# A change to a kernel

A Trainium2 kernel in raw Bass. Each change is traced through the code before it is run; then its result is given, and at the end why.

## The inputs

From the reference program:

~~~python
kernel_name = 'mk_adj_resnorm_d1_adj_r2_537992'
_drawn_inputs = setup_inputs
def setup_inputs(seed: int=0):
    np.random.seed(seed)
    _w = jnp.asarray
    def _rec_inputs():
        import jax
        import jax.numpy as jnp
        _gk = jax.random.key(seed)
        x = -0.0002422 + 1 * jax.random.normal(jax.random.fold_in(_gk, 1), (128, 128, 512), jnp.float32)
        _a = jax.random.bernoulli(jax.random.fold_in(_gk, 2), 0.125, (128, 128, 128))
        adj = _a.astype(jnp.int32)
        return (x, adj)
    x, adj = _rec_inputs()
    def _L0_gnn_setup():
        import jax, jax.numpy as jnp
        import numpy as np
        IN_DIM = 512
        OUT_DIM = 512
        BATCH = 128
        NUM_OBJS = 100
        key = jax.random.key(seed)
        k1, k2, k3, k4, k5 = jax.random.split(key, 5)
        stdv = 1.0 / np.sqrt(OUT_DIM)
        feature = jax.random.normal(k1, (BATCH, NUM_OBJS, IN_DIM), dtype=jnp.float32)
        graph = jax.random.randint(k2, (BATCH, NUM_OBJS, NUM_OBJS), 0, 2, dtype=jnp.int32)
        weight = jax.random.uniform(k3, (IN_DIM, OUT_DIM), dtype=jnp.float32, minval=-stdv, maxval=stdv)
        wq = jax.random.uniform(k4, (IN_DIM, OUT_DIM), dtype=jnp.float32, minval=-stdv, maxval=stdv)
        wk = jax.random.uniform(k5, (IN_DIM, OUT_DIM), dtype=jnp.float32, minval=-stdv, maxval=stdv)
        return {'feature': feature, 'graph': graph, 'weight': weight, 'wq': wq, 'wk': wk}
    _L0_gnn_all = _L0_gnn_setup()
    _L0_gnn_in = {k: v for k, v in _L0_gnn_all.items() if k in ('weight', 'wq', 'wk')}
    del _L0_gnn_all
    return {'x': x, 'adj': adj, 'L0_gnn_weight': _L0_gnn_in['weight'], 'L0_gnn_wq': _L0_gnn_in['wq'], 'L0_gnn_wk': _L0_gnn_in['wk']}
def setup_inputs(seed=0):
    import zlib
    import numpy as np
    out = dict(_drawn_inputs(seed))
    spreads = {}
    factors = {}
    for name, (base, spread) in spreads.items():
        noise = np.random.default_rng([zlib.crc32(name.encode()), seed]).standard_normal(out[name].shape)
        drawn = base * np.exp(spread * noise) if base else spread * noise
        out[name] = jnp.asarray(drawn.astype(out[name].dtype))
    for name, factor in factors.items():
        out[name] = (out[name] * factor).astype(out[name].dtype)
    return out
~~~

## The kernel

This version passes the check below. Parts that the changes do not touch are left out, as marked.

~~~python
from contextlib import ExitStack
import concourse.bass as bass
from concourse import mybir
F32 = mybir.dt.float32
F32R = mybir.dt.float32r
BF16 = mybir.dt.bfloat16
I32 = mybir.dt.int32
ALU = mybir.AluOpType
ACT = mybir.ActivationFunctionType
AX_X = mybir.AxisListType.X
P = 128
BANK = 512
HALF = 256
EPS = 1e-5
WARM_UP = 16
A11, A12, A22, S1, S2, S3, S4 = range(7)
PRODUCTS = (A11, S2, S1, S3, A12, A22, S4)
NTH = {k: n + 1 for n, k in enumerate(PRODUCTS)}
EACH = len(PRODUCTS)
FIRST = 2
A21 = S4
WHOLE = 8
def graph_attention_layernorm(nc, xt, x, adjt, w, wqt, wkt, out):
    pairs = xt.shape[0]
    nodes, d = x.shape[1], x.shape[2]
    chunks = d // P
    assert nodes == P and d == BANK and chunks == 4 and pairs % 4 == 0 and pairs >= 12
    rounds = pairs // 4
    x_q = x.rearrange("(q b) n d -> q n b d", b=2)
    out_q = out.rearrange("(q b) n d -> q n b d", b=2)
    ctx = ExitStack()
    with ctx:
        def sb(name, shape, dt=F32, to=ctx):
            return to.enter_context(nc.sbuf_tensor(name, shape, dt))
        def sem(name):
            return ctx.enter_context(nc.semaphore(name))
# ... lines 37 to 39 left out
        xo_hi0, xo_lo0 = sb("xo_hi0", [P, 7, 2, HALF], F32R), sb("xo_lo0", [P, 7, 2, HALF], F32R)
# ... lines 41 to 43 left out
        minus_half = sb("minus_half", [P, 2])
        ignored = sb("ignored", [P, 2])
        neg_max, row_sum, row_inv = sb("neg_max", [P, 2]), sb("row_sum", [P, 2]), sb("row_inv", [P, 2])
        x_sum = [sb(f"x_sum{s}", [P, 2]) for s in range(2)]
        neg_mean = [sb(f"neg_mean{s}", [P, 2]) for s in range(2)]
        square_sum = [sb(f"square_sum{s}", [P, 2]) for s in range(2)]
        var_eps = [sb(f"var_eps{s}", [P, 2]) for s in range(2)]
        rstd = [sb(f"rstd{s}", [P, 2]) for s in range(2)]
        offset = [sb(f"offset{s}", [P, 2]) for s in range(2)]
# ... lines 53 to 62 left out
        v_hi = [sb(f"v_hi{s}", [P, 2 * d], F32R) for s in range(2)]
        v_lo = [sb(f"v_lo{s}", [P, 2 * d], F32R) for s in range(2)]
        x_in = [sb(f"x_in{s}", [P, 2, d]) for s in range(2)]
        vt = [sb(f"vt{s}", [P, 3, HALF]) for s in range(2)]
        squares = sb("squares", [P, 2, d])
        x_in += [sb(f"x_in{s}", [P, 2, d]) for s in range(2, 4)]
        adj_in = [sb(f"adj_in{s}", [P, 2, nodes], I32) for s in range(2)]
        kept = [sb(f"kept{s}", [P, 2, nodes]) for s in range(2)]
        alpha_part = sb("alpha_part", [P, nodes])
        masked = sb("masked", [P, 2, nodes])
        expd = sb("expd", [P, 2, nodes])
        p_hi, p_lo = sb("p_hi", [P, 2, nodes], F32R), sb("p_lo", [P, 2, nodes], F32R)
        banks = ctx.enter_context(nc.psum_tensor("banks", [P, 8, BANK], F32))
        bank = [banks[:, i, :] for i in range(8)]
        v_a, v_b, v_c, y_a, y_b, y_c = bank[0:6]
        attended = bank[6:8]
        m_at = (0, 6)
        m_bank = [bank[m_at[i // 2] + i % 2] for i in range(chunks)]
        first_banks = (y_a, y_b), (v_c, y_c)
        def each_chunk(t, blocks):
            return t[:, blocks, :, :].rearrange("p k c n -> p c k n")
        def block_of(t, h, g):
            return t[:, 2 * h - 2:2 * h, (g - 1) * HALF:g * HALF]
        def m_block(h, g):
            return banks[:, m_at[h - 1]:m_at[h - 1] + 2, (g - 1) * HALF:g * HALF]
        def v_cols(t, s):
            return t[:, P:P + HALF] if s == 0 else t[:, 0:HALF]
        def alpha_cols(t, s):
            return t[:, 0:P] if s == 0 else t[:, HALF:HALF + P]
        def raw_of(r, k):
            if isinstance(r, int) and r * 4 + k in (2, 3):
                return early_raw[k % 2]
            return raw[k % 2]
        def each_pair(t):
            return t.rearrange("p (a b) -> p a b" if len(t.shape) == 2 else "p n (a b) -> p n a b", b=P)
        def both_slots(t):
            return each_pair(t)[:, ::3, :] if len(t.shape) == 2 else each_pair(t)[:, :, ::3, :]
# ... lines 100 to 103 left out
        x_loaded = [sem(f"x_loaded{s}") for s in range(4)]
        stored = [sem(f"stored{s}") for s in range(4)]
        m_done, y_done, v_done, attn_done = sem("m_done"), sem("y_done"), sem("v_done"), sem("attn_done")
# ... lines 107 to 114 left out
        wt_done, w_hi_done, wt_hi_done = sem("wt_done"), sem("w_hi_done"), sem("wt_hi_done")
        w_split, wt_split = sem("w_split"), sem("wt_split")
        x_hi_done = [sem(f"x_hi_done{s}") for s in range(2)]
        y_s1, y_c11_hi, y_c11_copied, y_hi_done = sem("y_s1"), sem("y_c11_hi"), sem("y_c11_copied"), sem("y_hi_done")
        v_s1, v_c11_hi, v_rest_hi, alpha_copied = sem("v_s1"), sem("v_c11_hi"), sem("v_rest_hi"), sem("alpha_copied")
        exp_done, p_hi_done, squared, normalised = sem("exp_done"), sem("p_hi_done"), sem("squared"), sem("normalised")
        x_lo_a = [sem(f"x_lo_a{s}") for s in range(2)]
        y_u2, y_u3, y_c22, y_c21, y_c12, y_c11_lo = (
            sem("y_u2"), sem("y_u3"), sem("y_c22"), sem("y_c21"), sem("y_c12"), sem("y_c11_lo"))
        v_u2, v_u3, v_c22, v_c21, v_c12, v_c11_lo, v_rest_lo = (
            sem("v_u2"), sem("v_u3"), sem("v_c22"), sem("v_c21"), sem("v_c12"), sem("v_c11_lo"), sem("v_rest_lo"))
        y_d_second, y_dc21_lo = sem("y_d_second"), sem("y_dc21_lo")
        alpha_added, masked_done, max_done, inv_done, p_lo_done = (
            sem("alpha_added"), sem("masked_done"), sem("max_done"), sem("inv_done"), sem("p_lo_done"))
        residual_done, mean_done, var_done = sem("residual_done"), sem("mean_done"), sem("var_done")
        x_sums = [sem(f"x_sums{s}") for s in range(2)]
        x_lo_s = [sem(f"x_lo_s{s}") for s in range(2)]
        y_d_first, y_lo_done = sem("y_d_first"), sem("y_lo_done")
        kept_done, rstd_done, offset_done = sem("kept_done"), sem("rstd_done"), sem("offset_done")
        M_NTH = {A11: 1, A12: 3, S4: 4, S1: 5, S2: 6, S3: 7, A22: 8}
        M_B12 = 2
        M_PARTS, W_PARTS, WT_PARTS = 8, 3, 3
        def there(r, k):
            return not isinstance(r, int) or 0 <= 4 * r + k < pairs
        def seven(r, k):
            return there(r, k) and (not isinstance(r, int) or 4 * r + k >= FIRST)
        block = ctx.enter_context(nc.Block())
        @block.sync
        def _(sp):
            def load_raw(r, k):
                sp.dma_start(raw_of(r, k)[:, 0:4, :], xt[r * 4 + k, :, :, :]).then_inc(raw_loaded[k % 2], 16)
            def next_raw(r, k):
                sp.wait_ge(x_lo_a[k % 2], (r * 2 + k // 2 - 1) * 2)
                sp.wait_ge(x_lo_s[k % 2], (r * 2 + k // 2 - 1) * 2)
                load_raw(r, k)
            def half(r, k):
                q = r * 4 + k
                if there(r, k + 2):
                    if there(r, k):
                        sp.wait_ge(kept_done, q + 1)
                    sp.dma_start(adj_in[k % 2][:, :, :], adjt[q + 2, :, :, :]).then_inc(adj_loaded[k % 2], 16)
                if k % 2 == 0 and seven(r, k) and there(r, k + 5):
                    next_raw(r, k + 5)
                if there(r, k - 2):
                    sp.wait_ge(normalised, q - 1)
                    s = (k - 2) % 4
                    sp.dma_start(out_q[q - 2, :, :, :], x_in[s][:, :, :]).then_inc(stored[s], 16)
                if there(r, k + 1):
                    s = (k + 1) % 4
                    if there(r, k - 3):
                        sp.wait_ge(stored[s], (r + (k + 1) // 4) * 16)
                    elif q == 1:
                        sp.wait_ge(w_split, W_PARTS)
                        sp.wait_ge(wt_split, WT_PARTS)
                    sp.dma_start(x_in[s][:, :, :], x_q[q + 1, :, :, :]).then_inc(x_loaded[s], 16)
                if k % 2 == 0 and there(r, k) and there(r, k + 6):
                    next_raw(r, k + 6)
            for o in range(chunks):
                sp.dma_start(wqt_raw[:, o, :], wqt[:, o, :]).then_inc(wqk_loaded[o], 16)
                if o >= 2:
                    sp.dma_start(wkt_raw[:, o, :], wkt[:, o, :]).then_inc(wqk_loaded[o], 16)
            for k in range(2):
                load_raw(0, k)
            sp.dma_start(w_raw[:, :, :], w).then_inc(w_loaded, 16)
            sp.wait_ge(wqk_split, 2 * chunks)
            for k in range(2, 4):
                sp.wait_ge(raw_loaded[k % 2], 16)
                load_raw(0, k)
            for k in range(4, 6):
                sp.wait_ge(first_x_lo[k % 2], 3)
                sp.wait_ge(raw_loaded[k % 2], 32)
                load_raw(0, k)
            sp.wait_ge(wt_split, 1)
            half(-1, 2)
            sp.wait_ge(m_split, M_PARTS)
            sp.wait_ge(x_lo_a[1], 2)
            sp.wait_ge(x_lo_s[1], 2)
            half(-1, 3)
            for k in range(4):
                half(0, k)
            with sp.Fori(1, rounds - 2) as r:
                for k in range(4):
                    half(r, k)
            for k in range(4):
                half(rounds - 2, k)
            for k in range(4):
                half(rounds - 1, k)
            half(rounds, 0)
            for b in range(2):
                sp.wait_ge(normalised, pairs + b)
                sp.dma_start(out_q[pairs - 1, :, b, :], x_in[3][:, b, :]).then_inc(stored[3], 16)
            for s in range(4):
                sp.wait_ge(stored[s], rounds * 16 + (16 if s == 3 else 0))
        @block.tensor
        def _(pe):
            def product(to, left, right, opens):
                (l_hi, l_lo), (r_hi, r_lo) = left, right
                for c in range(2):
                    for n, (lt, rt) in enumerate([(l_hi, r_hi), (l_hi, r_lo), (l_lo, r_hi)]):
                        last = nc.tensor.matmul(to, lt[:, c, :], rt[:, c, :], start=opens and c == n == 0,
                                                stop=c == 1 and n == 2, skip_group_check=not opens)
                return last
            def y_product(k, j, s, to, opens=False):
                cols = slice(j * P, (j + 1) * P)
                return product(to[:, 0:HALF], (m_hi[:, k, :, cols], m_lo[:, k, :, cols]),
                               (xo_hi[s][:, k, :, :], xo_lo[s][:, k, :, :]), opens).then_inc(y_done, 1)
            def v_product(k, slot, s, to, opens=False):
                nodes_of = slice(slot * P, (slot + 1) * P)
                left = xo_hi[s][:, k, :, nodes_of], xo_lo[s][:, k, :, nodes_of]
                if k in (A11, A12, A22, S1):
                    cols = slice(slot * P, slot * P + HALF + P)
                    to, right = to[:, 0:HALF + P], (wy_hi[:, k, :, cols], wy_lo[:, k, :, cols])
                else:
                    to, right = v_cols(to, slot), (wr_hi[:, k - S2, :, :], wr_lo[:, k - S2, :, :])
                return product(to, left, right, opens).then_inc(v_done, 1)
            def whole_y(k, j, right, to, opens=False):
                cols = slice(j * P, (j + 1) * P)
                blocks = slice(A11, A21 + 1, A21 - A11) if right == 0 else slice(A12, A22 + 1)
                return product(to.rearrange("p (a b) -> p a b", a=2), (m_hi[:, k, :, cols], m_lo[:, k, :, cols]),
                               (each_chunk(xo_hi[0], blocks), each_chunk(xo_lo[0], blocks)), opens
                               ).then_inc(first_y_done, 1)
            def whole_v(k, beside, slot, to, alpha, opens=False):
                nodes_of = slice(slot * P, (slot + 1) * P)
                left = xo_hi[0][:, k, :, nodes_of], xo_lo[0][:, k, :, nodes_of]
# ... lines 239 to 241 left out
            def first_step(j):
                one, other = first_banks[j]
                if j == 0:
                    for pp in range(2):
                        pe.wait_ge(first_x_lo[pp], 2)
                    pe.wait_ge(m_split, M_NTH[A11])
                whole_y(A11, j, 0, one, opens=True)
                if j == 0:
# ... lines 250 to 313 left out
            def half(r, k):
# ... lines 315 to 369 left out
                if has_v:
                    pe.wait_ge(v_s1, n + 1)
                    pe.wait_ge(y_lo_done, group * 3 + 3)
                    v_product(A12, slot, s, v_a)
                if has_y:
# ... lines 375 to 391 left out
                if has_y:
# ... lines 393 to 395 left out
                    y_product(S4, j, s_next, y_c)
            def attend(r, k):
                q = r * 4 + k
                s = k % 2
                pe.wait_ge(p_lo_done, q + 1)
                if seven(r, k):
                    pe.wait_ge(v_c11_lo, q - FIRST + 1)
                    pe.wait_ge(v_rest_lo, q - FIRST + 1)
                else:
                    pe.wait_ge(first_v_lo, 3 * (q + 1))
                if there(r, k - 1):
                    pe.wait_ge(residual_done, q * 2)
                for b in range(2):
                    cols = slice(b * d, (b + 1) * d)
                    terms = [(p_hi, v_hi[s]), (p_hi, v_lo[s]), (p_lo, v_hi[s])]
                    for n, (p, v) in enumerate(terms):
                        last = nc.tensor.matmul(attended[b], p[:, b, :], v[:, cols], start=n == 0, stop=n == 2)
                    last.then_inc(attn_done, 1)
            pe.wait_ge(zeros_set, 1)
            for _ in range(WARM_UP):
                nc.tensor.matmul(bank[2], zeros[:, 0:P], zeros[:, :], start=True, stop=True)
            def m_products(o, i):
                c = slice(i * P, (i + 1) * P)
                for n, (a, b) in enumerate([(wq_hi, wk_hi), (wq_hi, wk_lo), (wq_lo, wk_hi)]):
                    last = nc.tensor.matmul(m_bank[i], a[:, o, c], b[:, o, :], start=o == n == 0,
                                            stop=o == chunks - 1 and n == 2)
                return last
            for o in range(2):
                pe.wait_ge(wqk_split, 2 * (o + 1))
                for i in range(chunks):
                    m_products(o, i)
            for i in range(chunks):
                for o in range(2, chunks):
                    if i == 0:
                        pe.wait_ge(wqk_split, 2 * (o + 1))
                    last = m_products(o, i)
                last.then_inc(m_done, 1)
            for j in range(2):
                first_step(j)
            for k in range(2):
                first_half(k)
            for k in range(2, 4):
                half(0, k)
            with pe.Fori(1, rounds - 2) as r:
                for k in range(4):
                    half(r, k)
            for k in range(4):
                half(rounds - 2, k)
            for k in range(4):
                half(rounds - 1, k)
            attend(rounds, -1)
        @block.scalar
        def _(act):
            def free_of(r, k, whole, nth):
                q = r * 4 + k
                if seven(r, k - 4):
                    act.wait_ge(v_done, (q - 4 - FIRST) * EACH + NTH[nth])
                elif there(r, k - 4) and whole:
                    act.wait_ge(first_v_done, (q - 4) * WHOLE + whole)
            def x_hi_a11(r, k):
                s, pp = k // 2 % 2, k % 2
                act.wait_ge(raw_loaded[pp], (r * 2 + k // 2 + 1) * 16)
                free_of(r, k, 3, A11)
                nc.scalar.copy(xo_hi[s][:, A11, :, pp * P:(pp + 1) * P],
                               raw_of(r, k)[:, 1, :].rearrange("p (c n) -> p c n", c=2)).then_inc(x_hi_done[pp], 1)
            def x_hi_s123(r, k):
# ... lines 462 to 477 left out
            def y_s1_copy(r, k):
                m, j = r * 4 + k - FIRST, k % 2
                act.wait_ge(y_done, m * EACH + NTH[A11])
                if seven(r, k - 2):
                    before = r * 2 + k // 2 - 2
                    act.wait_ge(y_lo_done, before * 3 + 2 + j)
                    if j == 1:
                        act.wait_ge(y_dc21_lo, before + 1)
                nc.scalar.copy(yt[j][:, 3, :], y_a[:, 0:HALF]).then_inc(y_s1, 1)
            def y_c11(r, k):
                m, j = r * 4 + k - FIRST, k % 2
# ... lines 489 to 521 left out
            def v_rest(r, k):
                n, s = r * 4 + k - FIRST, k % 2
                act.wait_ge(v_c12, n + 1)
                nc.scalar.copy(v_hi[s][:, HALF:2 * d], vt[s][:, :, :].rearrange("p k n -> p (k n)")).then_inc(v_rest_hi, 1)
# ... lines 526 to 531 left out
            def exponent(r, k):
                q = r * 4 + k
                act.wait_ge(max_done, q + 1)
                if there(r, k - 1):
                    act.wait_ge(p_lo_done, q)
                for b in range(2):
                    last = nc.scalar.activation(expd[:, b, :], masked[:, b, :], ACT.Exp, bias=neg_max[:, b:b + 1],
                                                accum_out=row_sum[:, b:b + 1])
                last.then_inc(exp_done, 1)
# ... lines 541 to 548 left out
            def square(r, k):
                q, s, t = r * 4 + k, k % 4, k % 2
                act.wait_ge(residual_done, q * 2 + 2)
                if there(r, k - 2):
                    act.wait_ge(offset_done, q - 1)
                nc.scalar.activation(neg_mean[t][:, :], x_sum[t][:, :], ACT.Copy, scale=-1.0 / d).then_inc(mean_done, 1)
                act.wait_ge(mean_done, q + 1)
                for b in range(2):
                    last = nc.scalar.activation(squares[:, b, :], x_in[s][:, b, :], ACT.Square, bias=neg_mean[t][:, b:b + 1],
                                                accum_out=square_sum[t][:, b:b + 1])
                last.then_inc(squared, 1)
# ... lines 560 to 566 left out
            def half(r, k):
                j = k % 2
                if seven(r, k - 1) and there(r, k):
                    v_rest(r, k - 1)
                if there(r, k):
                    v_s1_copy(r, k)
                if j == 0 and there(r, k):
                    y_hi_c12(r, k + 1)
                if there(r, k + 2):
                    y_s1_copy(r, k + 2)
                if there(r, k + 4):
                    x_hi_a11(r, k + 4)
                if there(r, k - 1):
                    exponent(r, k - 1)
                    if not there(r, k):
                        v_rest(r, k - 1)
                if there(r, k):
                    copy_alpha(r, k)
                if there(r, k - 1):
                    p_high(r, k - 1)
                if j == 1 and there(r, k + 1):
                    y_hi_first_slot(r, k + 1)
                if there(r, k - 2):
                    square(r, k - 2)
                if there(r, k + 4):
                    x_hi_s123(r, k + 4)
                if there(r, k):
                    v_c11(r, k)
                if there(r, k + 2):
                    y_c11(r, k + 2)
                if there(r, k - 2):
                    normalise(r, k - 2)
                if there(r, k + 4):
                    x_hi_a2(r, k + 4)
                if j == 1 and there(r, k + 1):
                    y_hi_second_slot(r, k + 1)
                if j == 1 and there(r, k + 2):
                    y_hi_d_c21(r, k + 2)
                if there(r, k + 4):
                    x_hi_s4(r, k + 4)
# ... lines 607 to 677 left out
            act.wait_ge(wt_done, 4)
            nc.scalar.copy(wr_hi[:, 0:2, :, :], wt[:, 2:4, :, :]).then_inc(wt_hi_done, 1)
            x_hi_a11(0, 4)
            x_hi_s123(0, 4)
            first_v_c22(0)
            y_c11(0, 2)
            nc.scalar.copy(wr_hi[:, S4 - S2, :, :], block_of(w_raw, 2, 2)).then_inc(w_hi_done, 1)
            first_v_c11(0)
            first_v_c12_c21(0)
# ... lines 687 to 698 left out
            act.wait_ge(first_v_done, WHOLE + 6)
            w_t_hi(A22)
            first_v_c11(1)
            y_hi_second_slot(0, 2)
            first_v_c12_c21(1)
            x_hi_a2(0, 5)
            y_hi_d_c21(0, 3)
            x_hi_s4(0, 5)
            for k in range(2, 4):
                half(0, k)
            with act.Fori(1, rounds - 2) as r:
                for k in range(4):
                    half(r, k)
            for k in range(4):
                half(rounds - 2, k)
            for k in range(4):
                half(rounds - 1, k)
            half(rounds, 0)
            for b in range(2):
                one = slice(b, b + 1)
                act.wait_ge(residual_done, pairs * 2 - 1 + b)
                act.wait_ge(offset_done, pairs - 2)
                nc.scalar.activation(neg_mean[1][:, one], x_sum[1][:, one], ACT.Copy, scale=-1.0 / d).then_inc(mean_done, 1)
                act.wait_ge(mean_done, pairs + b)
                nc.scalar.activation(squares[:, b, :], x_in[3][:, b, :], ACT.Square, bias=neg_mean[1][:, one],
                                     accum_out=square_sum[1][:, one]).then_inc(squared, 1)
            for b in range(2):
                one = slice(b, b + 1)
                act.wait_ge(offset_done, pairs + b)
                nc.scalar.activation(x_in[3][:, b, :], x_in[3][:, b, :], ACT.Identity, bias=offset[1][:, one],
                                     scale=rstd[1][:, one]).then_inc(normalised, 1)
        @block.vector
        def _(dve):
            def low(lo, whole, hi):
                return nc.vector.tensor_tensor(lo, whole, hi.bitcast(F32), ALU.subtract)
            def add(to, one, other):
                return nc.vector.tensor_tensor(to, one, other, ALU.add)
            def x_lo_part(r, k, k0, k1, nth, done):
                s, pp = k // 2 % 2, k % 2
                n = slice(pp * P, (pp + 1) * P)
                dve.wait_ge(x_hi_done[pp], (r * 2 + k // 2 - 1) * 4 + nth)
                low(xo_lo[s][:, k0:k1, :, n], raw_of(r, k)[:, k0 + 1:k1 + 1, :].rearrange("p k (c n) -> p k c n", c=2),
                    xo_hi[s][:, k0:k1, :, n]).then_inc(done[pp], 1)
            def y_u2_add(r, k):
                m, j = r * 4 + k - FIRST, k % 2
                dve.wait_ge(y_s1, m + 1)
                dve.wait_ge(y_done, m * EACH + NTH[S2])
                add(yt[j][:, 1, :], y_b[:, 0:HALF], yt[j][:, 3, :]).then_inc(y_u2, 1)
            def y_u3_c22(r, k):
                m, j = r * 4 + k - FIRST, k % 2
                dve.wait_ge(y_done, m * EACH + NTH[S3])
                add(yt[j][:, 2, :], y_b[:, 0:HALF], yt[j][:, 3, :]).then_inc(y_u3, 1)
                dve.wait_ge(y_u3, m + 1)
                add(yt[j][:, 2, :], y_c[:, 0:HALF], yt[j][:, 2, :]).then_inc(y_c22, 1)
            def y_c11_low(r, k):
                j = k % 2
                dve.wait_ge(y_c11_hi, r * 4 + k - FIRST + 1)
                if j == 0:
                    dve.wait_ge(y_c11_copied, r * 2 + k // 2)
                    low(wy_lo[:, 0, 0, 0:P], y_a[:, 0:P], wy_hi[:, 0, 0, 0:P]).then_inc(y_c11_lo, 1)
                else:
                    low(both_slots(wy_lo[:, 0, 1, :]), each_pair(y_a[:, 0:HALF]), both_slots(wy_hi[:, 0, 1, :])
                        ).then_inc(y_c11_lo, 1)
            def y_c21_add(r, k):
                m, j = r * 4 + k - FIRST, k % 2
                dve.wait_ge(y_done, m * EACH + NTH[A22])
                add(yt[j][:, 3, :], y_b[:, 0:HALF], yt[j][:, 3, :]).then_inc(y_c21, 1)
            def y_diff(r, k):
                dve.wait_ge(y_c21, r * 4 + k - FIRST + 1)
                nc.vector.tensor_tensor(yt[1][:, 2, :], yt[1][:, 2, :], yt[1][:, 3, :], ALU.subtract).then_inc(y_d_second, 1)
            def y_lo_d_c21(r, k):
                dve.wait_ge(y_hi_done, (r * 2 + k // 2 - 1) * 4 + 3)
# ... lines 771 to 798 left out
            def keep(b, alpha, t):
                return nc.vector.scalar_tensor_tensor(out=masked[:, b, :], in0=alpha, scalar=0.0, in1=kept[t][:, b, :],
                                                      op0=ALU.max, op1=ALU.mult)
            def mask_first(r, k):
                q, s = r * 4 + k, k % 2
                dve.wait_ge(v_c11_hi, q - FIRST + 1)
                dve.wait_ge(kept_done, q + 1)
                if there(r, k - 1):
                    dve.wait_ge(exp_done, q)
                keep(0, alpha_cols(v_a, s), s)
# ... lines 809 to 817 left out
            def row_max(r, k):
                q = r * 4 + k
                dve.wait_ge(masked_done, q + 1)
                nc.vector.tensor_reduce(neg_max[:, :], masked[:, :, :], AX_X, ALU.max, negate=True).then_inc(max_done, 1)
            def v_rest_low(r, k):
                q, s = r * 4 + k, k % 2
                dve.wait_ge(v_rest_hi, q - FIRST + 1)
                low(v_lo[s][:, HALF:2 * d], vt[s][:, :, :].rearrange("p k n -> p (k n)"), v_hi[s][:, HALF:2 * d]
                    ).then_inc(v_rest_lo, 1)
            def divide(r, k):
                q = r * 4 + k
                dve.wait_ge(exp_done, q + 1)
                nc.vector.reciprocal(row_inv[:, :], row_sum[:, :]).then_inc(inv_done, 1)
            def p_low(r, k):
                q = r * 4 + k
                dve.wait_ge(p_hi_done, q + 1)
                for b in range(2):
                    last = nc.vector.scalar_tensor_tensor(out=p_lo[:, b, :], in0=expd[:, b, :], scalar=row_inv[:, b:b + 1],
                                                          in1=p_hi[:, b, :].bitcast(F32), op0=ALU.mult, op1=ALU.subtract)
                last.then_inc(p_lo_done, 1)
# ... lines 838 to 847 left out
            def variance(r, k):
                q, t = r * 4 + k, k % 2
                dve.wait_ge(squared, q + 1)
                nc.vector.tensor_scalar(var_eps[t][:, :], square_sum[t][:, :], 1.0 / d, EPS, ALU.mult, ALU.add
                                        ).then_inc(var_done, 1)
# ... lines 853 to 980 left out
            dve.wait_ge(w_hi_done, 3)
            low(wr_lo[:, S4 - S2, :, :], block_of(w_raw, 2, 2), wr_hi[:, S4 - S2, :, :]).then_inc(w_split, 1)
            first_v_c12_c21(0)
            row_max(0, 0)
# ... lines 985 to 992 left out
            y_c11_low(0, 3)
            residual(0, 0)
            y_c21_add(0, 3)
            y_diff(0, 3)
            first_v_c11(1)
            first_v_c12_c21(1)
            y_lo_d_c21(0, 3)
            x_lo_part(0, 5, A12, S1, 3, x_lo_a)
            for k in range(2, 4):
                half(0, k)
            with dve.Fori(1, rounds - 2) as r:
                for k in range(4):
                    half(r, k)
            for k in range(4):
                half(rounds - 2, k)
            for k in range(4):
                half(rounds - 1, k)
            half(rounds, 0)
            for b in range(2):
                dve.wait_ge(squared, pairs + b)
                nc.vector.tensor_scalar(var_eps[1][:, b:b + 1], square_sum[1][:, b:b + 1], 1.0 / d, EPS, ALU.mult, ALU.add
                                        ).then_inc(var_done, 1)
        @block.gpsimd
        def _(pool):
            def low(lo, whole, hi):
                return nc.gpsimd.tensor_tensor(lo, whole, hi.bitcast(F32), ALU.subtract)
            def s1_s3(r, k):
                pp, t = k % 2, raw_of(r, k)
                pool.wait_ge(raw_loaded[pp], (r * 2 + k // 2 + 1) * 16)
                nc.gpsimd.tensor_tensor(t[:, 4, :], t[:, 0, :], t[:, 3, :], ALU.add).then_inc(x_sums[pp], 1)
                nc.gpsimd.tensor_tensor(t[:, 6, :], t[:, 1, :], t[:, 0, :], ALU.subtract).then_inc(x_sums[pp], 1)
            def s2_s4(r, k):
                pp, t = k % 2, raw_of(r, k)
                pool.wait_ge(x_sums[pp], (r * 2 + k // 2 - 1) * 4 + 1)
                nc.gpsimd.tensor_tensor(t[:, 5, :], t[:, 4, :], t[:, 1, :], ALU.subtract).then_inc(x_sums[pp], 1)
                pool.wait_ge(x_sums[pp], (r * 2 + k // 2 - 1) * 4 + 3)
                nc.gpsimd.tensor_tensor(t[:, 7, :], t[:, 2, :], t[:, 5, :], ALU.subtract).then_inc(x_sums[pp], 1)
            def x_lo_part(r, k, k0, k1, nth):
                s, pp = k // 2 % 2, k % 2
                n = slice(pp * P, (pp + 1) * P)
                pool.wait_ge(x_hi_done[pp], (r * 2 + k // 2 - 1) * 4 + nth)
                low(xo_lo[s][:, k0:k1, :, n], raw[pp][:, k0 + 1:k1 + 1, :].rearrange("p k (c n) -> p k c n", c=2),
                    xo_hi[s][:, k0:k1, :, n]).then_inc(x_lo_s[pp], 1)
            def y_diff(r, k):
                pool.wait_ge(y_c21, r * 4 + k - FIRST + 1)
                nc.gpsimd.tensor_tensor(yt[0][:, 2, :], yt[0][:, 2, :], yt[0][:, 3, :], ALU.subtract).then_inc(y_d_first, 1)
            def y_lo_first_slot(r, k):
                pool.wait_ge(y_hi_done, (r * 4 + k - FIRST) * 2 + 1)
                low(wy_lo[:, 1:4, 0, 0:P], yt[0][:, 1:4, 0:P], wy_hi[:, 1:4, 0, 0:P]).then_inc(y_lo_done, 1)
            def y_lo_second_slot(r, k):
                pool.wait_ge(y_hi_done, (r * 4 + k - FIRST) * 2 + 2)
                low(wy_lo[:, 0:4, 0, 3 * P:BANK], yt[0][:, 0:4, P:HALF], wy_hi[:, 0:4, 0, 3 * P:BANK]
                    ).then_inc(y_lo_done, 1)
            def y_lo_c12(r, k):
                pool.wait_ge(y_hi_done, (r * 4 + k - FIRST - 1) * 2 + 4)
                low(both_slots(wy_lo[:, 1, 1, :]), each_pair(yt[1][:, 1, :]), both_slots(wy_hi[:, 1, 1, :])
                    ).then_inc(y_lo_done, 1)
            def edges_here(r, k):
                q, s = r * 4 + k, k % 2
                pool.wait_ge(adj_loaded[s], (r * 2 + k // 2 + 1) * 16)
                if there(r, k - 2):
                    pool.wait_ge(masked_done, q - 1)
            def keep(r, k):
                s = k % 2
                nc.gpsimd.tensor_scalar(kept[s][:, :, :], adj_in[s][:, :, :], 0.0, 0.0, ALU.is_equal, ALU.is_equal
                                        ).then_inc(kept_done, 1)
            def root(r, k):
                q, t = r * 4 + k, k % 2
                pool.wait_ge(var_done, q + 1)
                if there(r, k - 2):
                    pool.wait_ge(normalised, q - 1)
                nc.gpsimd.tensor_tensor(rstd[t][:, :], var_eps[t][:, :], minus_half[:, :], ALU.pow).then_inc(rstd_done, 1)
                pool.wait_ge(rstd_done, q + 1)
                nc.gpsimd.tensor_tensor(offset[t][:, :], neg_mean[t][:, :], rstd[t][:, :], ALU.mult).then_inc(offset_done, 1)
            def half(r, k):
                j = k % 2
                if there(r, k):
                    edges_here(r, k)
                if j == 1 and there(r, k + 1):
                    y_diff(r, k + 1)
                if j == 0 and seven(r, k):
                    y_lo_c12(r, k + 1)
                if there(r, k):
                    keep(r, k)
                if j == 0 and there(r, k - 1) and there(r, k + 3):
                    x_lo_part(r, k + 3, S4, S4 + 1, 4)
                if j == 1 and there(r, k + 1):
                    y_lo_first_slot(r, k + 1)
                if there(r, k - 2):
                    root(r, k - 2)
                if there(r, k + 4):
                    x_lo_part(r, k + 4, S1, S4, 2)
                if there(r, k + 5):
                    s1_s3(r, k + 5)
                if j == 1 and there(r, k + 1):
                    y_lo_second_slot(r, k + 1)
                if there(r, k + 5):
                    s2_s4(r, k + 5)
                if j == 0 and there(r, k + 4):
                    x_lo_part(r, k + 4, S4, S4 + 1, 4)
            nc.gpsimd.memset(minus_half[:, :], -0.5).then_inc(half_set, 1)
            nc.gpsimd.memset(zeros[:, :], 0.0).then_inc(zeros_set, 1)
            for k in range(2, 4):
                s1_s3(0, k)
                s2_s4(0, k)
            pool.wait_ge(w_loaded, 16)
            nc.gpsimd.tensor_tensor(wt[:, 1, :, :], block_of(w_raw, 1, 2), block_of(w_raw, 1, 1), ALU.subtract
                                    ).then_inc(wt_done, 1)
            nc.gpsimd.tensor_tensor(wt[:, 3, :, :], block_of(w_raw, 2, 2), block_of(w_raw, 1, 2), ALU.subtract
                                    ).then_inc(wt_done, 1)
            pool.wait_ge(wt_done, 1)
            nc.gpsimd.tensor_tensor(wt[:, 2, :, :], block_of(w_raw, 2, 2), wt[:, 1, :, :], ALU.subtract
                                    ).then_inc(wt_done, 1)
            pool.wait_ge(wt_done, 3)
            nc.gpsimd.tensor_tensor(wt[:, 0, :, :], block_of(w_raw, 2, 1), wt[:, 2, :, :], ALU.subtract
                                    ).then_inc(wt_done, 1)
            s1_s3(0, 4)
            s2_s4(0, 4)
            pool.wait_ge(half_set, 1)
            pool.wait_ge(wt_hi_done, 1)
            low(wr_lo[:, 0:2, :, :], wt[:, 2:4, :, :], wr_hi[:, 0:2, :, :]).then_inc(wt_split, 1)
            half(0, 0)
            cols = slice(P, P + HALF)
            for k, nth in ((S1, 2), (A22, 3)):
                if k == A22:
                    half(0, 1)
                pool.wait_ge(wt_hi_done, nth)
                low(wy_lo[:, k, :, cols], wt[:, k - A22, :, :], wy_hi[:, k, :, cols]).then_inc(wt_split, 1)
            for k in range(2, 4):
                half(0, k)
            with pool.Fori(1, rounds - 2) as r:
                for k in range(4):
                    half(r, k)
            for k in range(4):
                half(rounds - 2, k)
            for k in range(4):
                half(rounds - 1, k)
            half(rounds, 0)
            for b in range(2):
                one = slice(b, b + 1)
                pool.wait_ge(var_done, pairs + b)
                pool.wait_ge(normalised, pairs - 2)
                nc.gpsimd.tensor_tensor(rstd[1][:, one], var_eps[1][:, one], minus_half[:, one], ALU.pow).then_inc(rstd_done, 1)
                pool.wait_ge(rstd_done, pairs + b)
                nc.gpsimd.tensor_tensor(offset[1][:, one], neg_mean[1][:, one], rstd[1][:, one], ALU.mult
                                        ).then_inc(offset_done, 1)
def kernel(x, adj, L0_gnn_weight, L0_gnn_wq, L0_gnn_wk):
    import numpy as np
    import concourse.bacc as bacc
    from concourse.bass_utils import run_bass_kernel_spmd
    x, adj = np.asarray(x), np.asarray(adj)
    batch, nodes, d = x.shape
    pairs, chunks = batch // 2, d // P
    def rows_in_chunks(m):
        m = np.asarray(m)
        return np.ascontiguousarray(m.reshape(chunks, P, m.shape[1]).transpose(1, 0, 2))
    halves = x.reshape(pairs, 2, nodes, 2, 2, P).transpose(0, 5, 1, 3, 4, 2)
    quarters = np.stack([halves[:, :, 1, 0], halves[:, :, 0, 0], halves[:, :, 0, 1], halves[:, :, 1, 1]], axis=2)
    arrays = {
        "xt": np.ascontiguousarray(quarters).reshape(pairs, P, 4, 2 * nodes),
        "x": np.ascontiguousarray(x),
# ... lines 1154 to 1159 left out
    args = {k: nc.dram_tensor(f"in_{k}", a.shape, mybir.dt.from_np(a.dtype), kind="ExternalInput").ap()
            for k, a in arrays.items()}
    out = nc.dram_tensor("out_y", x.shape, F32, kind="ExternalOutput").ap()
# ... lines 1163 to 1166 left out
~~~

## The check

Each version is built for the chip and then run in the instruction-level simulator with its race detector on. The run must end, and the outputs must be finite and agree with the reference within bounds. A version can fail by a data race, a semaphore race, a deadlock, NaN or inf, wrong values, a read of memory that it has not written, or a refusal by the build. The simulator fills memory that was never written with NaN and refuses most reads of bytes that still belong to an earlier tile.

## Change 1, to the kernel above

~~~diff
--- before.py
+++ after.py
@@ -17,6 +17,8 @@
 PRODUCTS = (A11, S2, S1, S3, A12, A22, S4)
 NTH = {k: n + 1 for n, k in enumerate(PRODUCTS)}
 EACH = len(PRODUCTS)
+LAST_PRODUCTS = (A11, S1, A12, A22, S2, S4, S3)
+LAST_NTH = {k: n + 1 for n, k in enumerate(LAST_PRODUCTS)}
 FIRST = 2
 A21 = S4
 WHOLE = 8
@@ -81,6 +83,8 @@
         first_banks = (y_a, y_b), (v_c, y_c)
         def each_chunk(t, blocks):
             return t[:, blocks, :, :].rearrange("p k c n -> p c k n")
+        last_attended = v_a, v_b
+        last_p_hi, last_p_lo = xo_hi0[:, 0, :, 0:P], xo_lo0[:, 0, :, 0:P]
         def block_of(t, h, g):
             return t[:, 2 * h - 2:2 * h, (g - 1) * HALF:g * HALF]
         def m_block(h, g):
@@ -127,6 +131,12 @@
         alpha_added, masked_done, max_done, inv_done, p_lo_done = (
             sem("alpha_added"), sem("masked_done"), sem("max_done"), sem("inv_done"), sem("p_lo_done"))
         residual_done, mean_done, var_done = sem("residual_done"), sem("mean_done"), sem("var_done")
+        last_u2, last_u3, last_c21 = sem("last_u2"), sem("last_u3"), sem("last_c21")
+        last_u5, last_c12, last_c22 = sem("last_u5"), sem("last_c12"), sem("last_c22")
+        last_c11_lo, last_v_hi, last_v_lo = sem("last_c11_lo"), sem("last_v_hi"), sem("last_v_lo")
+        last_normalised = [sem(f"last_normalised{i}") for i in range(4)]
+        last_mean, last_centred, last_squared, last_var, last_rstd = (
+            sem("last_mean"), sem("last_centred"), sem("last_squared"), sem("last_var"), sem("last_rstd"))
         x_sums = [sem(f"x_sums{s}") for s in range(2)]
         x_lo_s = [sem(f"x_lo_s{s}") for s in range(2)]
         y_d_first, y_lo_done = sem("y_d_first"), sem("y_lo_done")
@@ -197,11 +207,13 @@
                     half(r, k)
             for k in range(4):
                 half(rounds - 2, k)
-            for k in range(4):
+            for k in range(3):
                 half(rounds - 1, k)
-            half(rounds, 0)
+            for i in range(2):
+                sp.wait_ge(last_normalised[i], 1)
+                sp.dma_start(out_q[pairs - 3 + i, :, :, :], x_in[1 + i][:, :, :]).then_inc(stored[1 + i], 16)
             for b in range(2):
-                sp.wait_ge(normalised, pairs + b)
+                sp.wait_ge(last_normalised[2 + b], 1)
                 sp.dma_start(out_q[pairs - 1, :, b, :], x_in[3][:, b, :]).then_inc(stored[3], 16)
             for s in range(4):
                 sp.wait_ge(stored[s], rounds * 16 + (16 if s == 3 else 0))
@@ -411,6 +423,39 @@
                     for n, (p, v) in enumerate(terms):
                         last = nc.tensor.matmul(attended[b], p[:, b, :], v[:, cols], start=n == 0, stop=n == 2)
                     last.then_inc(attn_done, 1)
+            def last_half():
+                q, group = pairs - 1, rounds * 2 - 2
+                n = q - FIRST
+                pe.wait_ge(y_c11_lo, n + 1)
+                pe.wait_ge(y_lo_done, group * 3 + 2)
+                pe.wait_ge(v_c11_lo, n)
+                v_product(A11, 1, 1, v_a, opens=True)
+                pe.wait_ge(v_c12, n)
+                pe.wait_ge(y_dc21_lo, group + 1)
+                v_product(S1, 1, 1, v_c, opens=True)
+                pe.wait_ge(v_s1, n + 1)
+                pe.wait_ge(y_lo_done, group * 3 + 3)
+                v_product(A12, 1, 1, v_a)
+                v_product(A22, 1, 1, y_a, opens=True)
+                pe.wait_ge(v_c21, n)
+                pe.wait_ge(alpha_added, n)
+                v_product(S2, 1, 1, v_b, opens=True)
+                pe.wait_ge(y_c21, n + 1)
+                v_product(S4, 1, 1, y_b, opens=True)
+                pe.wait_ge(y_c12, n + 1)
+                v_product(S3, 1, 1, y_c, opens=True)
+                attend(rounds - 1, 2)
+                pe.wait_ge(p_lo_done, q + 1)
+                pe.wait_ge(last_c11_lo, 1)
+                pe.wait_ge(masked_done, q + 1)
+                pe.wait_ge(last_u2, 1)
+                for b in range(2):
+                    pe.wait_ge(last_v_lo, b + 1)
+                    cols = slice(b * d, (b + 1) * d)
+                    terms = [(last_p_hi, v_hi[1]), (last_p_hi, v_lo[1]), (last_p_lo, v_hi[1])]
+                    for t, (p, v) in enumerate(terms):
+                        last = nc.tensor.matmul(last_attended[b], p[:, b, :], v[:, cols], start=t == 0, stop=t == 2)
+                    last.then_inc(attn_done, 1)
             pe.wait_ge(zeros_set, 1)
             for _ in range(WARM_UP):
                 nc.tensor.matmul(bank[2], zeros[:, 0:P], zeros[:, :], start=True, stop=True)
@@ -441,9 +486,9 @@
                     half(r, k)
             for k in range(4):
                 half(rounds - 2, k)
-            for k in range(4):
+            for k in range(3):
                 half(rounds - 1, k)
-            attend(rounds, -1)
+            last_half()
         @block.scalar
         def _(act):
             def free_of(r, k, whole, nth):
@@ -711,22 +756,43 @@
                     half(r, k)
             for k in range(4):
                 half(rounds - 2, k)
-            for k in range(4):
+            for k in range(3):
                 half(rounds - 1, k)
-            half(rounds, 0)
+            q, n, r = pairs - 1, pairs - 1 - FIRST, rounds - 1
+            v_rest(r, 2)
+            act.wait_ge(v_done, n * EACH + LAST_NTH[A11])
+            act.wait_ge(v_rest_lo, n - 1)
+            nc.scalar.copy(vt[1][:, 1, :], v_cols(v_a, 1)).then_inc(v_s1, 1)
+            exponent(r, 2)
+            act.wait_ge(v_done, n * EACH + LAST_NTH[S1])
+            act.wait_ge(alpha_added, n)
+            nc.scalar.copy(alpha_part[:, :], alpha_cols(v_c, 1)).then_inc(alpha_copied, 1)
+            p_high(r, 2)
+            act.wait_ge(v_done, n * EACH + LAST_NTH[A12])
+            act.wait_ge(attn_done, q * 2 - 2)
+            nc.scalar.copy(v_hi[1][:, 0:HALF], v_cols(v_a, 1)).then_inc(v_c11_hi, 1)
+            square(r, 1)
+            exponent(r, 3)
+            act.wait_ge(inv_done, q + 1)
             for b in range(2):
-                one = slice(b, b + 1)
-                act.wait_ge(residual_done, pairs * 2 - 1 + b)
-                act.wait_ge(offset_done, pairs - 2)
-                nc.scalar.activation(neg_mean[1][:, one], x_sum[1][:, one], ACT.Copy, scale=-1.0 / d).then_inc(mean_done, 1)
-                act.wait_ge(mean_done, pairs + b)
-                nc.scalar.activation(squares[:, b, :], x_in[3][:, b, :], ACT.Square, bias=neg_mean[1][:, one],
-                                     accum_out=square_sum[1][:, one]).then_inc(squared, 1)
-            for b in range(2):
-                one = slice(b, b + 1)
-                act.wait_ge(offset_done, pairs + b)
-                nc.scalar.activation(x_in[3][:, b, :], x_in[3][:, b, :], ACT.Identity, bias=offset[1][:, one],
-                                     scale=rstd[1][:, one]).then_inc(normalised, 1)
+                last = nc.scalar.activation(last_p_hi[:, b, :], expd[:, b, :], ACT.Identity, scale=row_inv[:, b:b + 1])
+            last.then_inc(p_hi_done, 1)
+            act.wait_ge(last_c12, 1)
+            nc.scalar.copy(v_hi[1][:, HALF:d], vt[1][:, 0, :]).then_inc(last_v_hi, 1)
+            act.wait_ge(last_c21, 1)
+            act.wait_ge(last_c22, 1)
+            nc.scalar.copy(v_hi[1][:, d:2 * d], vt[1][:, 1:3, :].rearrange("p k n -> p (k n)")).then_inc(last_v_hi, 1)
+            square(r, 2)
+            one = slice(0, 1)
+            act.wait_ge(residual_done, q * 2 + 1)
+            act.wait_ge(offset_done, q - 1)
+            nc.scalar.activation(neg_mean[1][:, one], x_sum[1][:, one], ACT.Copy, scale=-1.0 / d).then_inc(mean_done, 1)
+            act.wait_ge(mean_done, q + 1)
+            nc.scalar.activation(squares[:, 0, :], x_in[3][:, 0, :], ACT.Square, bias=neg_mean[1][:, one],
+                                 accum_out=square_sum[1][:, one]).then_inc(squared, 1)
+            act.wait_ge(offset_done, q + 1)
+            nc.scalar.activation(x_in[3][:, 0, :], x_in[3][:, 0, :], ACT.Identity, bias=offset[1][:, one],
+                                 scale=rstd[1][:, one]).then_inc(last_normalised[2], 1)
         @block.vector
         def _(dve):
             def low(lo, whole, hi):
@@ -1005,13 +1071,78 @@
                     half(r, k)
             for k in range(4):
                 half(rounds - 2, k)
-            for k in range(4):
+            for k in range(3):
                 half(rounds - 1, k)
-            half(rounds, 0)
+            q, n, r = pairs - 1, pairs - 1 - FIRST, rounds - 1
+            row_max(r, 2)
+            v_rest_low(r, 2)
+            divide(r, 2)
+            p_low(r, 2)
+            mask_first(r, 3)
+            dve.wait_ge(v_done, n * EACH + LAST_NTH[A22])
+            dve.wait_ge(alpha_copied, n + 1)
+            add(masked[:, 1, :], alpha_cols(y_a, 1), alpha_part[:, :]).then_inc(alpha_added, 1)
+            dve.wait_ge(alpha_added, n + 1)
+            keep(1, masked[:, 1, :], 1).then_inc(masked_done, 1)
+            row_max(r, 3)
+            p1, u2, u3 = vt[1][:, 1, :], vt[1][:, 0, :], vt[1][:, 2, :]
+            dve.wait_ge(v_s1, n + 1)
+            dve.wait_ge(v_done, n * EACH + LAST_NTH[S2])
+            add(u2, v_cols(v_b, 1), p1).then_inc(last_u2, 1)
+            dve.wait_ge(last_u2, 1)
+            dve.wait_ge(v_done, n * EACH + LAST_NTH[S3])
+            add(u3, v_cols(y_c, 1), u2).then_inc(last_u3, 1)
+            add(u2, v_cols(v_c, 1), u2).then_inc(last_u5, 1)
+            divide(r, 3)
+            dve.wait_ge(last_u5, 1)
+            add(u2, v_cols(y_b, 1), u2).then_inc(last_c12, 1)
+            dve.wait_ge(last_u3, 1)
+            add(p1, v_cols(y_a, 1), u3).then_inc(last_c21, 1)
+            dve.wait_ge(last_c21, 1)
+            add(u3, v_cols(v_c, 1), u3).then_inc(last_c22, 1)
+            low(v_lo[1][:, 0:HALF], v_cols(v_a, 1), v_hi[1][:, 0:HALF]).then_inc(last_c11_lo, 1)
+            dve.wait_ge(p_hi_done, q + 1)
             for b in range(2):
-                dve.wait_ge(squared, pairs + b)
-                nc.vector.tensor_scalar(var_eps[1][:, b:b + 1], square_sum[1][:, b:b + 1], 1.0 / d, EPS, ALU.mult, ALU.add
-                                        ).then_inc(var_done, 1)
+                last = nc.vector.scalar_tensor_tensor(out=last_p_lo[:, b, :], in0=expd[:, b, :], scalar=row_inv[:, b:b + 1],
+                                                      in1=last_p_hi[:, b, :].bitcast(F32), op0=ALU.mult, op1=ALU.subtract)
+            last.then_inc(p_lo_done, 1)
+            variance(r, 1)
+            dve.wait_ge(last_v_hi, 1)
+            low(v_lo[1][:, HALF:d], vt[1][:, 0, :], v_hi[1][:, HALF:d]).then_inc(last_v_lo, 1)
+            dve.wait_ge(last_v_hi, 2)
+            low(v_lo[1][:, d:2 * d], vt[1][:, 1:3, :].rearrange("p k n -> p (k n)"), v_hi[1][:, d:2 * d]).then_inc(last_v_lo, 1)
+            residual(r, 2)
+            dve.wait_ge(x_loaded[3], rounds * 16)
+            dve.wait_ge(mean_done, q - 1)
+            for b in range(2):
+                dve.wait_ge(attn_done, q * 2 + b + 1)
+                nc.vector.scalar_tensor_tensor(out=x_in[3][:, b, :], in0=last_attended[b], scalar=0.0, in1=x_in[3][:, b, :],
+                                               op0=ALU.add, op1=ALU.add, accum_out=x_sum[1][:, b:b + 1]
+                                               ).then_inc(residual_done, 1)
+            variance(r, 2)
+            one, batch = slice(1, 2), x_in[3][:, 1, :]
+            dve.wait_ge(residual_done, pairs * 2)
+            nc.vector.tensor_scalar(neg_mean[1][:, one], x_sum[1][:, one], -1.0 / d, 0.0, ALU.mult, ALU.add).then_inc(last_mean, 1)
+            dve.wait_ge(last_mean, 1)
+            nc.vector.tensor_scalar(batch, batch, neg_mean[1][:, one], 0.0, ALU.add, ALU.add).then_inc(last_centred, 1)
+            dve.wait_ge(last_centred, 1)
+            nc.vector.scalar_tensor_tensor(out=squares[:, 1, :], in0=batch, scalar=1.0, in1=batch, op0=ALU.mult, op1=ALU.mult,
+                                           accum_out=square_sum[1][:, one]).then_inc(last_squared, 1)
+            dve.wait_ge(squared, q + 1)
+            nc.vector.tensor_scalar(var_eps[1][:, 0:1], square_sum[1][:, 0:1], 1.0 / d, EPS, ALU.mult, ALU.add
+                                    ).then_inc(var_done, 1)
+            dve.wait_ge(last_squared, 1)
+            nc.vector.tensor_scalar(var_eps[1][:, one], square_sum[1][:, one], 1.0 / d, EPS, ALU.mult, ALU.add
+                                    ).then_inc(last_var, 1)
+            dve.wait_ge(last_var, 1)
+            nc.vector.tensor_tensor(rstd[1][:, one], var_eps[1][:, one], minus_half[:, one], ALU.mult).then_inc(last_rstd, 1)
+            dve.wait_ge(offset_done, q)
+            for b in range(2):
+                last = nc.vector.tensor_scalar(x_in[2][:, b, :], x_in[2][:, b, :], rstd[0][:, b:b + 1], offset[0][:, b:b + 1],
+                                               ALU.mult, ALU.add)
+            last.then_inc(last_normalised[1], 1)
+            dve.wait_ge(last_rstd, 1)
+            nc.vector.tensor_scalar(batch, batch, rstd[1][:, one], 0.0, ALU.mult, ALU.add).then_inc(last_normalised[3], 1)
         @block.gpsimd
         def _(pool):
             def low(lo, whole, hi):
@@ -1125,17 +1256,23 @@
                     half(r, k)
             for k in range(4):
                 half(rounds - 2, k)
-            for k in range(4):
+            for k in range(3):
                 half(rounds - 1, k)
-            half(rounds, 0)
+            edges_here(rounds - 1, 3)
+            keep(rounds - 1, 3)
+            root(rounds - 1, 1)
+            pool.wait_ge(offset_done, pairs - 2)
             for b in range(2):
-                one = slice(b, b + 1)
-                pool.wait_ge(var_done, pairs + b)
-                pool.wait_ge(normalised, pairs - 2)
-                nc.gpsimd.tensor_tensor(rstd[1][:, one], var_eps[1][:, one], minus_half[:, one], ALU.pow).then_inc(rstd_done, 1)
-                pool.wait_ge(rstd_done, pairs + b)
-                nc.gpsimd.tensor_tensor(offset[1][:, one], neg_mean[1][:, one], rstd[1][:, one], ALU.mult
-                                        ).then_inc(offset_done, 1)
+                last = nc.gpsimd.tensor_scalar(x_in[1][:, b, :], x_in[1][:, b, :], rstd[1][:, b:b + 1], offset[1][:, b:b + 1],
+                                               ALU.mult, ALU.add)
+            last.then_inc(last_normalised[0], 1)
+            root(rounds - 1, 2)
+            one = slice(0, 1)
+            pool.wait_ge(var_done, pairs)
+            pool.wait_ge(last_normalised[0], 1)
+            nc.gpsimd.tensor_tensor(rstd[1][:, one], var_eps[1][:, one], minus_half[:, one], ALU.pow).then_inc(rstd_done, 1)
+            pool.wait_ge(rstd_done, pairs)
+            nc.gpsimd.tensor_tensor(offset[1][:, one], neg_mean[1][:, one], rstd[1][:, one], ALU.mult).then_inc(offset_done, 1)
 def kernel(x, adj, L0_gnn_weight, L0_gnn_wq, L0_gnn_wk):
     import numpy as np
     import concourse.bacc as bacc
~~~

### Trace

1. The hunks, in order.
- Constants: `LAST_PRODUCTS`, `LAST_NTH` give a new product order for the last pair.
- Views: `last_attended` is banks 0 and 1. `last_p_hi`/`last_p_lo` are block 0, columns 0:P of `xo_hi0`/`xo_lo0`, shape [P, 2, P].
- About 18 new semaphores, `last_*`.
- sync: stores `x_in[1]`, `x_in[2]` and the halves of `x_in[3]` on `last_normalised[0..3]`.
- tensor: `last_half()` replaces `half(rounds-1, 3)` and `attend(rounds, -1)`. Its products and the last attention use banks 0 to 5.
- scalar: the tail is written out and keeps only batch 0 of the last normalisation.
- vector: a Winograd tail, the softmax low part, residuals, then batch 1 normalised wholly here, and pair `pairs-2` too.
- gpsimd: normalises pair `pairs-3` and computes `rstd`/`offset` for pair `pairs-2` and for batch 0 of the last pair.

2. Are the tail's PSUM openings free? Let q = pairs-1 and n = pairs-3. `y_a` is reopened by A22 after `y_c11_lo >= n+1`, whose producer is its last low-part reader. `y_b` is reopened after `y_c21 >= n+1`, `y_c` after `y_c12 >= n+1`, and `v_b` after `v_c21 >= n` and `alpha_added >= n`. Banks 0 and 1 are reused as `last_attended` after `last_c11_lo`, `masked_done >= q+1` and `last_u2`. These cover the low-part read and the alpha read of `v_a`, and the only tail read of `v_b`. The earlier pair's helpers are partly left out, so their exact last readers stay unseen.

3. Is the algebra of the new order right? u2 = S2 + A11 and u3 = S3 + u2. Then u2 becomes S1 + u2, and c12 adds S4. c21 = A22 + u3 and c22 = S1 + u3. The y side has the same form, with products accumulated in its banks. Alpha for batch 1 is A22 in `y_a` plus S1 copied to `alpha_part`, and batch 0 is A11 + A12 in `v_a`. DVE reads `y_b` (S4, sixth) after waiting for S3 (seventh). The Trainium skill's TensorE page says matmuls complete in program order, so that holds.

4. Is `vt[1]` ordered? `v_s1`, `last_u2`, `last_u3`, `last_u5`, `last_c12`, `last_c21` and `last_c22` guard each read-after-write. ScalarE copies `vt[1][:, 0, :]` to HALF:d after `last_c12`, and slots 1 and 2 to d:2d after `last_c21` and `last_c22`. `v_hi[1]` is overwritten after `attn_done >= 2q-2`, which covers pairs 0 to q-2, the last user of slot 1.

5. Is `last_p_hi` over `xo_hi0` safe? The last pair's products use slot 1, `xo_hi[1]`. ScalarE has already waited for the last pair's A12, and the earlier matmuls on slot 0 are done by then. The bytes are written before PE reads them, because `p_lo_done >= q+1` follows `p_hi_done >= q+1`.

6. Can the tail hang? `exponent(r, 3)` needs `max_done` q+1, which comes from `row_max(r, 3)`. That row max needs A22 and `alpha_copied` n+1, issued earlier on ScalarE. DVE's `divide(r, 3)` needs `exp_done` q+1, and just before `exponent(r, 3)` ScalarE issues `square(r, 1)`. `attend(rounds-1, 2)` needs `p_lo_done` q, produced early in DVE's tail. `square(r, 2)` needs `residual(r, 2)`, issued after both `last_v_lo` increments, and these need only the ScalarE copies before `square(r, 2)`. GpSimd's final `rstd` needs `var_done >= pairs`; DVE supplies it from `squared >= q+1`. No cycle appears, subject to the omitted halves.

7. Counts: `mean_done` and `squared` reach q+1 through batch 0 alone. `var_done`, `rstd_done` and `offset_done` reach pairs, because batch 1 uses `last_mean`, `last_var` and `last_rstd`. `normalised` stops at pairs-3, just what `root(rounds-1, 2)` asks for. The stores reach rounds*16, and `stored[3]` gets 16 more.

8. Is DVE's write of `neg_mean[1][:, 1:2]` ordered after GpSimd's `root(rounds-1, 1)`, which reads `neg_mean[1][:, :]`? Before that write DVE has `squared >= q`, from `square(r, 2)`. That square waited for only `offset_done >= pairs-3`, while root(r, 1) makes it pairs-2. The printed waits give no edge. Likewise `rstd[1][:, 1:2]` is written before `dve.wait_ge(offset_done, q)`, while GpSimd's normalisation of `x_in[1]` reads that column. `squared >= q+1` carries `offset_done >= pairs-2`, so it covers the root but not the later `tensor_scalar`. These are two possible write-after-read races. In time GpSimd is far ahead: its reads need only `variance(r, 1)`, and DVE first does the low parts, the residuals and the whole last attention wait.

9. What does DVE compute for batch 1 of the last pair? `neg_mean` = -sum/d, `batch` is centred in place, `square_sum` is the sum of squares, and `var_eps` = sum/d + 1e-5. All of this is right. Then comes:
`nc.vector.tensor_tensor(rstd[1][:, one], var_eps[1][:, one], minus_half[:, one], ALU.mult)`.
The GpSimd form of the same step, in `root` and in the batch 0 tail, uses `ALU.pow` with the same -0.5 operand, giving var^-0.5. Here the result is -0.5·(var+eps).

10. Does anything later mend it? The final line is `nc.vector.tensor_scalar(batch, batch, rstd[1][:, one], 0.0, ALU.mult, ALU.add)` with `last_normalised[3]`, and sync then stores `x_in[3][:, 1, :]`. No other engine writes that half. With x near unit variance plus the attended residual, var is about 1 or above. The true factor is at most about 1 and positive, while the computed one is about -0.5 or further below zero. Every element of graph 127 comes out with the wrong sign: 128 × 512 finite, order-one errors.

11. Are the operands legal? DVE `tensor_tensor` with mult on two [P, 1] SBUF operands has nothing unusual. `minus_half` is written at GpSimd's start, and GpSimd work that DVE waited on follows `half_set`, so it is not unwritten. The new two-input DVE adds take one PSUM input each.

12. Weighing: the multiply in place of the power is met on every schedule and spoils a whole output graph, with finite numbers. The missing edges on `neg_mean[1]` and `rstd[1]` are the rival and would count as a data race if the detector judges purely by ordering edges. The certain fault ranks first, so the forecast is wrong values in the last graph of the batch.

Verdict before the run: it gives wrong values (chance of passing: 2 in 100).

### Result

The version failed with a data race.

~~~text
RaceCondition: Single-core race (core 0)
WRITE(neg_mean1) without proper synchronization with prior op READ(neg_mean1) which is Pool instruction #694, but this WRITE is only synchronized with Pool instructions through #692.
Prior Instruction I-4698 :  PL TensorTensor wait:S[rstd_done]>=62 out=[dt.float32@offset1_set:[[2, 128], [1, 2]]] in=[dt.float32@neg_mean1_set:[[2, 128], [1, 2]], dt.float32@rstd1_set:[[2, 128], [1, 2]]] op=AluOpType.mult  update:S[offset_done]++1
Current Instruction I-4258 : DVE TensorScalarPtr wait:S[residual_done]>=128 out=[dt.float32@neg_mean1_set+1:[[2, 128], [1, 1]]] in=[dt.float32@x_sum1_set+1:[[2, 128], [1, 1]], -0.001953125, 0] op0=AluOpType.mult reverse0=False op1=AluOpType.add reverse1=False apply_transpose=False is_tensor_scalar_addr=False is_scalar_tensor_tensor=False is_tensor_tensor_scan=False negate_second_output=False  update:S[last_mean]++1
~~~

## Trying a fix

Step 8 found this race: DVE's `neg_mean1` write, I-4258, lacks an edge after Pool #694, I-4698, whose `offset_done` increment makes 62; DVE is synchronised only through #692. Mend its `rstd[1]` sibling and step 9's `ALU.mult` too, using Pool's already proven power form.

~~~diff
--- before.py
+++ after.py
@@ -1123,4 +1123,5 @@
             one, batch = slice(1, 2), x_in[3][:, 1, :]
             dve.wait_ge(residual_done, pairs * 2)
+            dve.wait_ge(offset_done, q - 1)
             nc.vector.tensor_scalar(neg_mean[1][:, one], x_sum[1][:, one], -1.0 / d, 0.0, ALU.mult, ALU.add).then_inc(last_mean, 1)
             dve.wait_ge(last_mean, 1)
@@ -1135,6 +1136,4 @@
             nc.vector.tensor_scalar(var_eps[1][:, one], square_sum[1][:, one], 1.0 / d, EPS, ALU.mult, ALU.add
                                     ).then_inc(last_var, 1)
-            dve.wait_ge(last_var, 1)
-            nc.vector.tensor_tensor(rstd[1][:, one], var_eps[1][:, one], minus_half[:, one], ALU.mult).then_inc(last_rstd, 1)
             dve.wait_ge(offset_done, q)
             for b in range(2):
@@ -1274,4 +1273,6 @@
             pool.wait_ge(rstd_done, pairs)
             nc.gpsimd.tensor_tensor(offset[1][:, one], neg_mean[1][:, one], rstd[1][:, one], ALU.mult).then_inc(offset_done, 1)
+            pool.wait_ge(last_var, 1)
+            nc.gpsimd.tensor_tensor(rstd[1][:, 1:2], var_eps[1][:, 1:2], minus_half[:, 1:2], ALU.pow).then_inc(last_rstd, 1)
 def kernel(x, adj, L0_gnn_weight, L0_gnn_wq, L0_gnn_wk):
     import numpy as np
~~~

The wait for `offset_done >= q - 1` orders the `neg_mean[1]` write after Pool's read. The `rstd[1]` write moves to Pool after `last_normalised[0]`, and the power gives the right factor. DVE signals `last_var` before waiting for `last_rstd`, and Pool's earlier waits need nothing later from DVE, so no cycle shows. Existing counts are unchanged. A second race involving left-out helpers is the main risk, but the printed orders look closed. Chance of passing: 87 in 100.

The patched version passed the check.

The pass confirms that the printed waits now order both column writes, with outputs within bounds; the patched version was not run on a chip. It cures the fault. It gives up part of the change: batch 1's `rstd` leaves DVE and queues on GpSimd behind batch 0's tail. No run tested a hunk alone.

## Why change 1 failed

The deciding rule, from the message, is that a write needs a wait edge from the earlier read on another engine; elapsed time gives none. Before the change, ScalarE wrote this column, after `act.wait_ge(offset_done, pairs - 2)`; the move to DVE dropped that wait.

On a chip the engines are independent, and the Trainium skill's architecture page calls unsynchronised access to the same memory a real hazard. If DVE came first, `offset[1]` for batch 1 of pair 61 would be wrong. DVE does much work beforehand, so an actual overlap looks unlikely; not run.

The trace in hindsight. Step 12 went wrong. Step 8 had already found this missing edge, with the right counts, but closed with "In time GpSimd is far ahead", and step 12 then ranked "The certain fault ranks first". It was left unchecked that the race detector judges edges and objects at the write, whereas wrong values appear only when finished outputs are compared. The stated check runs with the detector on. In DVE's program order the `neg_mean` write also precedes the `ALU.mult` line, so the race is met first on both counts.

The value fault of steps 9 and 10 follows from the code, but no run showed it at an output. The patched version does not have it: the DVE multiply is removed and GpSimd computes `ALU.pow` after `last_var`.

Step 8's second race, on `rstd[1]`, is gone too. The write now sits on GpSimd, after `pool.wait_ge(last_normalised[0], 1)`, the completion of the `tensor_scalar` that read that column.

To carry over. When a tail moves a write of a double-buffered statistic to another engine, find the semaphore value that the last reader on each other engine raises and check that the new writer's waits reach it, directly or through other engines' waits, one column included. With a race detector on, rank a proved missing edge above a value error that only the final comparison shows.
